# Transformer block: quantised multi-head attention, then a top-two mixture of experts

A Trainium2 kernel in raw Bass, and a series of changes to it. Each change is traced through the code, then its result is given.

The attention part normalises `acc` in three chunks of token tiles, turns them on TensorE, rounds them to an 8-bit float grid and widens them into `xq`. For each group of heads the weights land in `w_raw`, are centred in place, and are split into a high and a low part in `w_ring`, so that float32r matmuls keep precision. A software pipeline over groups and batch elements then projects, normalises heads, takes the softmax and accumulates the output projection in `acc`. The expert part routes each token to two experts, runs slots of gathered rows and scatters the sums. Each engine has its own program, and named semaphores counted upwards order every hand-over between engines.

## The inputs

The reference program's inputs, by name, type and shape:

~~~text
x: float32 [4, 256, 256]
ctx_2048: float32 [4, 256, 256]
g_xattn: float32 [1]
g_ffn: float32 [1]
L0_xattn_ln_w: float32 [256]
L0_xattn_ln_b: float32 [256]
L0_xattn_wq: float32 [2048, 256]
L0_xattn_wq_scale: float32 []
L0_xattn_q_in_scale: float32 [256]
L0_xattn_wqx: float32 [2048, 256]
L0_xattn_wqx_scale: float32 []
L0_xattn_qx_in_scale: float32 [256]
L0_xattn_wk: float32 [1024, 256]
L0_xattn_wk_scale: float32 []
L0_xattn_k_in_scale: float32 [256]
L0_xattn_wv: float32 [1024, 256]
L0_xattn_wv_scale: float32 []
L0_xattn_v_in_scale: float32 [256]
L0_xattn_w_kv_x: float32 [2048, 256]
L0_xattn_qln_w: float32 [128]
L0_xattn_qln_b: float32 [128]
L0_xattn_kln_w: float32 [128]
L0_xattn_kln_b: float32 [128]
L0_xattn_qxln_w: float32 [128]
L0_xattn_qxln_b: float32 [128]
L0_xattn_kxln_w: float32 [128]
L0_xattn_kxln_b: float32 [128]
L0_xattn_wproj: float32 [256, 4096]
L0_xattn_proj_w_scale: float32 []
L0_xattn_proj_in_scale: float32 []
L0_xattn_proj_smooth: float32 [4096]
L0_ffn_w_gate: float32 [256, 8]
L0_ffn_w1: float32 [8, 256, 512]
L0_ffn_w3: float32 [8, 256, 512]
L0_ffn_w2: float32 [8, 512, 256]
~~~

## The kernel

This version passes the check below. Parts that the changes do not touch are left out, as marked.

~~~python
from contextlib import ExitStack
import concourse.bass as bass
from concourse import mybir
P = 128
F32, F32R = mybir.dt.float32, mybir.dt.float32r
BF16, F16, I16 = mybir.dt.bfloat16, mybir.dt.float16, mybir.dt.int16
ALU = mybir.AluOpType
ACT = mybir.ActivationFunctionType
AX = mybir.AxisListType.X
EPS = 1e-5
FP8_MAX = 448.0
GRID = 2.0 ** -8
CLIP = FP8_MAX * GRID
ROUND7 = 1.5 * 2.0 ** 23 * 2.0 ** 7
WHOLE = 1.5 * 2.0 ** 23
C_LNW, C_LNB, C_INS, C_HLN, C_SMOOTH, C_SCAL = 0, 2, 4, 12, 20, 52
N_COLS = 60
S_WQ, S_WQX, S_WK, S_WV, S_PROJ, S_PIN, S_GX, S_GF = range(8)
def attention(nc, x, ctxT, wT, wkvT, wpT, cols, eye, acc, attn_gate, ident, col, half, spare, row_norm):
    B, S, H = x.shape
    T = B * S
    NT = T // P
    KT = H // P
    ST = S // P
    D = P
    G = 8
    BLK = 8 * D
    NC_C = 6
    HC = 2 * S
    es = ExitStack()
    with es:
        def sb(name, shape, dt=F32):
            return es.enter_context(nc.sbuf_tensor(name, shape, dt))
        def sem(name):
            return es.enter_context(nc.semaphore(name))
        def bank(name):
            return es.enter_context(nc.psum_tensor(name, [P, 512], F32))
# ... lines 38 to 46 left out
        QN = 2 * ST * NC_C * D
# ... lines 48 to 50 left out
        ctx_lo = sb("ctx_lo", [P, KT, T], F32R)
        w_raw = spare[:].rearrange("p (k c) -> p k c", k=KT)
        x1 = spare[:].rearrange("p (t h) -> p t h", t=NT)
        x1_stat6 = sb("x1_stat6", [P, NT, 6])
        x1_mv = sb("x1_mv", [P, NT, 2])
        x1_rstd = sb("x1_rstd", [P, NT])
        w_sum = sb("w_sum", [P, KT, NC_C])
        w_scale = sb("w_scale", [P, KT, 8])
        w_mean = sb("w_mean", [P, KT, NC_C])
        w_ring = sb("w_ring", [P, 2, 2, KT, BLK], F32R)
        wp_raw = sb("wp_raw", [P, 4, H])
# ... lines 62 to 79 left out
        y_bf = sb("y_bf", [P, 2, 2 * S], BF16)
        y16 = sb("y16", [P, 2, 2 * S], F16)
        cq = sb("cq", [P, 2, 2, 2 * S], F32R)
        gate = sb("gate", [P, 4])
        pj_a, pj_b = bank("pj_a"), bank("pj_b")
        s_bank = [bank("s_0"), bank("s_1")]
        t_bank = [bank("t_0"), bank("t_1")]
        o_bank, acc_bank = bank("o_bank"), bank("acc_bank")
        cols_loaded = sem("cols_loaded")
        x_loaded = [sem(f"x_loaded_{c}") for c in range(3)]
        ctx_loaded = [sem(f"ctx_loaded_{c}") for c in range(3)]
        w_loaded, wp_loaded = sem("w_loaded"), sem("wp_loaded")
        consts_ready, ln_stats, ln_chain, ln_rstd = sem("consts_ready"), sem("ln_stats"), sem("ln_chain"), sem("ln_rstd")
        z_ready, zt_done = sem("z_ready"), sem("zt_done")
        xq_y, xq_clip, xq_grid, xq_ready = sem("xq_y"), sem("xq_clip"), sem("xq_grid"), sem("xq_ready")
        first_centred = sem("first_centred")
        ln_shift_part, ln_shift = sem("ln_shift_part"), sem("ln_shift")
        ctx_hi_done, ctx_split = sem("ctx_hi_done"), sem("ctx_split")
        w_summed, w_centred = sem("w_summed"), sem("w_centred")
        w_hi_done, w_ready = sem("w_hi_done"), sem("w_ready")
        wp_hi_done, wp_ready = sem("wp_hi_done"), sem("wp_ready")
        pj_done, stats_ready, var_eps, rstd_ready, normq_done, normkv_done = (
            sem("pj_done"), sem("stats_ready"), sem("var_eps"), sem("rstd_ready"),
            sem("normq_done"), sem("normkv_done"))
        tq_done, aff_done, qhi_done, khi_done, ksplit_done, qsplit_done, xsplit_done = (
            sem("tq_done"), sem("aff_done"), sem("qhi_done"), sem("khi_done"), sem("ksplit_done"),
            sem("qsplit_done"), sem("xsplit_done"))
        scores_done, max_done, exp_done, rsum_ready, probs_ready = (
            sem("scores_done"), sem("max_done"), sem("exp_done"), sem("rsum_ready"), sem("probs_ready"))
        pt_done, pthi_done, ptlo_done = sem("pt_done"), sem("pthi_done"), sem("ptlo_done")
        pv_done, o_read, clip_done, grid_done, cq_done = (
# ... lines 111 to 113 left out
        x1_stats, x1_mean, x1_eps, x1_rstd_ready = sem("x1_stats"), sem("x1_mean"), sem("x1_eps"), sem("x1_rstd_ready")
        act_gate, w_meaned, w_scales_ready = sem("act_gate"), sem("w_meaned"), sem("w_scales_ready")
        ones_set, inverted = sem("ones_set"), sem("inverted")
        pool_gate, sync_gate, var_eps0 = sem("pool_gate"), sem("sync_gate"), sem("var_eps0")
        W_DMAS = 6
        U = B * G
# ... lines 120 to 123 left out
        def input_tile(n):
            c = min(n // 8, 2)
            i, w = n - 8 * c, (chunks[c][1] - chunks[c][0]) * P
            typ, k = (i // KT, i % KT) if c < 2 else (i % 4, i // 4)
            if c < 2:
                src = t_bank[c][:, k * w:(k + 1) * w]
                y, y_int = (homes[c].bitcast(d)[:, i * w:(i + 1) * w] for d in (BF16, F16))
            else:
                src = t_bank[k][:]
                home = (y_bf, y16)[i % 2]
                y, y_int = (home[:, i // 2 % 2, :].bitcast(d) for d in (BF16, F16))
            to = xq[:, typ, k, chunks[c][0] * P:chunks[c][1] * P]
            return c, typ * KT + k, src, y, y_int, to
# ... lines 137 to 148 left out
        def _(sp):
# ... lines 150 to 152 left out
            def load_w(g):
                for blk, src, at, n in ((0, wq_v, g * 2 * D, 2), (2, wq_v, g * 2 * D + 2 * G * D, 2),
                                        (4, wq_v, g * D + 4 * G * D, 1), (7, wq_v, g * D + 5 * G * D, 1),
                                        (5, wkv_v, g * D, 1), (6, wkv_v, g * D + G * D, 1)):
                    sp.dma_start(w_raw[:, :, blk * D:(blk + n) * D],
                                 src[:, :, bass.ds(at, n * D)]).then_inc(w_loaded, 16)
            def load_wp(g):
# ... lines 160 to 188 left out
        def _(pe):
            def project_q(v, par, b, st, to=pj_a, free=None):
                n = 2 * v + st if free is None else free
                t0 = (b * ST + st) * P
                if above(n, 0):
                    pe.wait_ge(normq_done, n)
                for typ, c0 in ((0, 0), (1, 2 * D)):
                    for i, (k, part) in enumerate(((0, 0), (0, 1), (1, 0), (1, 1))):
                        m = pe.matmul(to[:, c0:c0 + 2 * D], xq[:, typ, k, t0:t0 + P],
                                      w_ring[:, par, part, k, c0:c0 + 2 * D], start=i == 0, stop=i == 3)
                m.then_inc(pj_done, 1)
            def project_kv(v, par, b, st, to=pj_b, free=None):
                n = 2 * v + st if free is None else free
                t0 = (b * ST + st) * P
                if above(n, 0):
                    pe.wait_ge(normkv_done, n)
                for typ, c0, o0 in ((2, 4 * D, 0), (3, 7 * D, 3 * D)):
                    for i, (k, part) in enumerate(((0, 0), (0, 1), (1, 0), (1, 1))):
                        pe.matmul(to[:, o0:o0 + D], xq[:, typ, k, t0:t0 + P],
                                  w_ring[:, par, part, k, c0:c0 + D], start=i == 0, stop=i == 3)
                trio = [(k, c, part) for k in range(KT) for c, part in ((ctx_hi, 0), (ctx_hi, 1), (ctx_lo, 0))]
                for i, (k, c, part) in enumerate(trio):
                    m = pe.matmul(to[:, D:3 * D], c[:, k, t0:t0 + P], w_ring[:, par, part, k, 5 * D:7 * D],
                                  start=i == 0, stop=i == len(trio) - 1)
                m.then_inc(pj_done, 1)
            def scores(u, b, a, st):
                f = 4 * u + 2 * a + st
                if st == 0 and a == 0:
                    pe.wait_ge(ksplit_done, u + 1)
                    pe.wait_ge(qsplit_done, u + 1)
                if st == 0 and a == 1:
                    pe.wait_ge(xsplit_done, u + 1)
                if above(f, 1):
                    pe.wait_ge(exp_done, f - 1)
                kc = 2 * HC + a * S
                for h in range(2):
                    qc = a * HC + h * S + st * P
                    for i, (l, r) in enumerate(((qk_hi, qk_hi), (qk_hi, qk_lo), (qk_lo, qk_hi))):
                        m = pe.matmul(s_bank[st][:, h * S:(h + 1) * S], l[:, b % 2, qc:qc + P],
                                      r[:, b % 2, kc:kc + S], start=i == 0, stop=i == 2)
                m.then_inc(scores_done, 1)
# ... lines 230 to 277 left out
            def turn_input(c):
# ... lines 279 to 281 left out
                for k in range(KT):
                    for j, t in enumerate(range(*chunks[c])):
                        to = t_bank[c][:, (k * 2 + j) * P:(k * 2 + j + 1) * P] if c < 2 else t_bank[k][:, j * P:(j + 1) * P]
                        m = pe.transpose(to, acc[:, t, k * P:(k + 1) * P], ident[:])
                m.then_inc(zt_done, 1)
            pe.wait_ge(cols_loaded, 32)
            turn_input(0)
            turn_input(1)
            pe.wait_ge(xq_ready, 8)
            pe.wait_ge(w_ready, 1)
            for n in range(2):
                project_q(0, 0, 0, n, early_banks[n][0], 0)
                if n == 0:
                    pe.wait_ge(ctx_split, 1)
                project_kv(0, 0, 0, n, early_banks[n][1], 0)
            pe.wait_ge(xq_ready, 16)
            pe.wait_ge(ctx_split, 2)
            project_q(1, 0, 1, 0, o_bank, 0)
            project_kv(1, 0, 1, 0, acc_bank, 0)
            turn_input(2)
            turn_heads(0, 0, 0, s_bank[0])
            turn_heads(0, 0, 1, s_bank[1])
            turn_heads(0, 0, 2, pj_b)
            project_q(1, 0, 1, 1, pj_a, 1)
            scores(0, 0, 0, 0)
            scores(0, 0, 0, 1)
            pe.wait_ge(aff_done, 3)
            project_kv(1, 0, 1, 1, pj_b, 1)
            pe.wait_ge(xq_y, 20)
            turn_probs(0, 0, 0)
            scores(0, 0, 1, 0)
            scores(0, 0, 1, 1)
            turn_probs(0, 0, 1)
            pe.wait_ge(xq_ready, 24)
            pe.wait_ge(ctx_split, 3)
            project_q(2, 0, 2, 0, o_bank, 3)
            project_kv(2, 0, 2, 0, acc_bank, 3)
            turn_heads(1, 1, 0)
            turn_heads(1, 1, 1)
            project_q(2, 0, 2, 1, pj_a, 4)
            project_kv(2, 0, 2, 1, pj_b, 4)
            pe.wait_ge(normq_done, 5)
            values(0, 0, 0)
            turn_heads(1, 1, 2)
            def step(g, par, b):
                u = 4 * g + b
                gv, pv, bv = later(g, par, b, 2)
                bh = later(g, par, b, 1)[2]
                g1, p1, b1 = later(g, par, b, -1)
                g2, p2, b2 = later(g, par, b, -2)
                if above(u, 0):
                    turn_probs(u - 1, 1, 0)
                scores(u, b, 0, 0)
                scores(u, b, 0, 1)
                if below(u + 1):
                    turn_heads(u + 1, bh, 0)
                if below(u + 2):
                    if bv == 0:
                        pe.wait_ge(w_ready, gv + 1)
                    project_q(u + 2, pv, bv, 0)
                if above(u, 0):
                    turn_probs(u - 1, 1, 1)
                if below(u + 2):
                    project_kv(u + 2, pv, bv, 0)
                if above(u, 1):
                    out_project(g2, p2, b2, u - 2, 1)
                if above(u, 0):
                    values(u - 1, b1, 1)
                turn_probs(u, 0, 0)
                if below(u + 1):
                    turn_heads(u + 1, bh, 1)
                scores(u, b, 1, 0)
                scores(u, b, 1, 1)
                turn_probs(u, 0, 1)
                if below(u + 2):
                    project_q(u + 2, pv, bv, 1)
                    project_kv(u + 2, pv, bv, 1)
                values(u, b, 0)
                if above(u, 0):
                    out_project(g1, p1, b1, u - 1, 0)
                if below(u + 1):
                    turn_heads(u + 1, bh, 2)
# ... lines 364 to 371 left out
        def _(act):
# ... lines 373 to 377 left out
            def square_kv(v, b, st, src=pj_b):
                act.wait_ge(pj_done, 2 * (2 * v + st) + 2)
                for j in range(2):
                    act.activation(sq_junk[:, 4 + j, :], src[:, j * D:(j + 1) * D], ACT.Square, scale=float(D) ** -0.5,
                                   accum_out=ssq[:, st, 4 + j:5 + j])
                if st == 0 and above(v, B - 1):
                    act.wait_ge(pv_done, 2 * v - 2 * B + 2)
                act.copy(v_hi[:, b, st, :], src[:, 2 * D:4 * D]).then_inc(stats_ready, 1)
# ... lines 386 to 404 left out
                m.then_inc(aff_done, 1)
            def smooth(g, u, a):
                n = 2 * u + a
                act.wait_ge(pv_done, n + 1)
                if not isinstance(n, int):
                    act.sem_inc(act_gate, 1)
                if above(n, 1):
                    act.wait_ge(clip_done, n - 1)
                    if not isinstance(n, int):
                        act.sem_inc(act_gate, 1)
                for h in range(2):
                    m = act.activation(y_bf[:, a, h * S:(h + 1) * S], o_bank[:, h * S:(h + 1) * S], ACT.Copy,
                                       scale=inv_smooth[:, bass.ds(g * 2 + a * 16 + h, 1)])
                m.then_inc(o_read, 1)
            def weights_hi(g, par, c):
                if g == 0:
                    act.wait_ge((w_centred, first_centred)[c // 2], 1)
                else:
                    act.wait_ge(w_centred, 2 * g + c // 2)
                if c == 0 and g > 1:
                    act.wait_ge(pj_done, 16 * (g - 1))
                k, c0 = c // 2, (c % 2) * BLK // 2
                act.copy(w_ring[:, par, 0, k, c0:c0 + BLK // 2], w_raw[:, k, c0:c0 + BLK // 2]).then_inc(w_hi_done, 1)
            act.wait_ge(cols_loaded, 32)
            act.activation(gate[:, 0:1], col[:, C_SCAL + S_GX:C_SCAL + S_GX + 1], ACT.Tanh).then_inc(gated, 1)
            def affine_in(n):
                c, col_i, src, to, _, _ = input_tile(n)
                act.wait_ge(zt_done, c + 1)
                if n >= 20:
                    act.wait_ge(xq_ready, n - 3)
                act.activation(to, src, ACT.Identity, scale=in_scale[:, col_i:col_i + 1],
                               bias=in_shift[:, col_i:col_i + 1]).then_inc(xq_y, 1)
            def split_ctx(c):
                act.wait_ge(ctx_loaded[c], 16)
# ... lines 439 to 489 left out
            def prepare(g, b, place):
                if g + 1 < G and b < 2:
                    c = 2 * b + place if g > 0 else (b - 1) * 9 + 2 * place
                    for n in ((c,) if g > 0 else (c, c + 1)):
                        if 0 <= n < 4:
                            weights_hi(g + 1, (g + 1) % 2, n)
            def step(g, par, b):
                u = 4 * g + b
                bv = (b + 2) % B
                g1 = later(g, par, b, -1)[0]
                affine(u, 2)
                if above(u, 0):
                    probs_hi(u - 1, 1, 0)
                prepare(g, b, 0)
                if below(u + 1):
                    affine(u + 1, 0)
                if above(u, 0):
                    exps(u, 0, 0)
                    probs_hi(u - 1, 1, 1)
                if below(u + 2):
                    square_q(u + 2, 0)
                    square_kv(u + 2, bv, 0)
                if above(u, 0):
                    exps(u, 0, 1)
                prepare(g, b, 1)
                if above(u, 0):
                    smooth(g1, u - 1, 1)
                probs_hi(u, 0, 0)
                if below(u + 1):
                    affine(u + 1, 1)
                probs_hi(u, 0, 1)
                exps(u, 1, 0)
                if below(u + 2):
                    square_q(u + 2, 1)
                    square_kv(u + 2, bv, 1)
                exps(u, 1, 1)
                smooth(g, u, 0)
# ... lines 527 to 531 left out
        def _(dve):
            def head_bc(r, n):
                return r.rearrange("p (n o) -> p n o", o=1).broadcast_to([P, n, D])
            def normalise_q(v, b, st, src=pj_a):
                dve.wait_ge(rstd_ready, 2 * v + st + 1)
                dve.tensor_tensor(qn[:, b % 2, st, 0:4 * D].rearrange("p (n d) -> p n d", d=D),
                                  src[:].rearrange("p (n d) -> p n d", d=D), head_bc(rstd[:, st, 0:4], 4),
                                  ALU.mult).then_inc(normq_done, 1)
            def normalise_kv(v, b, st, src=pj_b):
                dve.wait_ge(rstd_ready, 2 * v + st + 1)
                dve.tensor_tensor(qn[:, b % 2, st, 4 * D:6 * D].rearrange("p (n d) -> p n d", d=D),
                                  src[:, 0:2 * D].rearrange("p (n d) -> p n d", d=D),
                                  head_bc(rstd[:, st, 4:6], 2), ALU.mult)
                dve.tensor_tensor(v_lo[:, b, st, :], src[:, 2 * D:4 * D], v_hi[:, b, st, :].bitcast(F32),
                                  ALU.subtract).then_inc(normkv_done, 1)
            def split_heads(u, b, i):
                c = slice(*((0, HC), (2 * HC, 3 * HC), (HC, 2 * HC))[i])
                if i == 1:
                    dve.wait_ge(aff_done, 3 * u + 2)
                    dve.tensor_copy(qk_hi[:, b % 2, c], qk[:, c]).then_inc(khi_done, 1)
                    dve.wait_ge(khi_done, u + 1)
                else:
                    dve.wait_ge(qhi_done, 2 * u + 1 + i // 2)
                dve.tensor_tensor(qk_lo[:, b % 2, c], qk[:, c], qk_hi[:, b % 2, c].bitcast(F32),
                                  ALU.subtract).then_inc((qsplit_done, ksplit_done, xsplit_done)[i], 1)
# ... lines 557 to 560 left out
            def row_sum(u, a, st):
                dve.wait_ge(exp_done, 4 * u + 2 * a + st + 1)
                dve.reciprocal(rsum[:, st, :], psumm[:, st, :]).then_inc(rsum_ready, 1)
# ... lines 564 to 568 left out
            def quantise(u, a):
# ... lines 570 to 575 left out
                dve.tensor_scalar(y16[:, a, :].bitcast(I16), y16[:, a, :].bitcast(I16), ROUND7, -ROUND7,
                                  ALU.add, ALU.add).then_inc(grid_done, 1)
            def accumulate(u, b):
                dve.wait_ge(out_done, u + 1)
                a = acc[:, b * ST:(b + 1) * ST, :].rearrange("p s h -> p (s h)")
                if u < B:
                    dve.tensor_copy(a, acc_bank[:]).then_inc(acc_read, 1)
                else:
                    dve.tensor_tensor(a, acc_bank[:], a, ALU.add).then_inc(acc_read, 1)
            def x1_tiles(b):
                tiles = range(b * ST, (b + 1) * ST)
# ... lines 587 to 589 left out
                for t in tiles:
                    dve.scalar_tensor_tensor(x1[:, t, :], acc[:, t, :], attn_gate[:, 0:1], x1[:, t, :],
                                             ALU.mult, ALU.add).then_inc(x1_ready, 1)
                for t in tiles:
                    dve.wait_ge(x1_ready, t + 1)
# ... lines 595 to 603 left out
            def sum_weights(g, k):
                dve.wait_ge(w_loaded, 16 * W_DMAS * (g + 1))
                dve.tensor_reduce(w_sum[:, k], w_raw[:, k, 0:NC_C * D].rearrange("p (n d) -> p n d", d=D), AX,
                                  ALU.add).then_inc(w_summed, 1)
                dve.wait_ge(w_summed, KT * g + (1 - k if g == 0 else k) + 1)
                dve.tensor_scalar(w_mean[:, k], w_sum[:, k], -1.0 / D, None, ALU.mult).then_inc(w_meaned, 1)
            def centre_weights(g, k, blocks):
                dve.wait_ge(w_meaned, KT * g + (1 - k if g == 0 else k) + 1)
                for n in blocks:
                    w = w_raw[:, k, n * D:(n + 1) * D]
                    if n < NC_C:
                        m = dve.tensor_scalar(w, w, w_mean[:, k, n:n + 1], w_scale[:, k, n:n + 1], ALU.add, ALU.mult)
                    else:
                        m = dve.tensor_scalar(w, w, w_scale[:, k, n:n + 1], None, ALU.mult)
                if n == 7:
                    m.then_inc(w_centred, 1)
            def weights_lo(g, par, c):
                dve.wait_ge(w_hi_done, 4 * g + ((c + 2) % 4 if g == 0 else c) + 1)
                k, c0 = c // 2, (c % 2) * BLK // 2
                m = dve.tensor_tensor(w_ring[:, par, 1, k, c0:c0 + BLK // 2], w_raw[:, k, c0:c0 + BLK // 2],
                                      w_ring[:, par, 0, k, c0:c0 + BLK // 2].bitcast(F32), ALU.subtract)
                if c == (1 if g == 0 else 3):
                    m.then_inc(w_ready, 1)
            def row_stats(c):
                tiles = range(*chunks[c])
                dve.wait_ge(x_loaded[c], 16)
                for t in tiles:
                    dve.bn_stats(stat6[:, t, :], acc[:, t, :]).then_inc(ln_chain, 1)
                dve.wait_ge(ln_chain, tiles[-1] + 1)
                for t in tiles:
                    m = dve.bn_aggr(mv[:, t, :], stat6[:, t, :])
                m.then_inc(ln_stats, 1)
            def row_normalise(c):
                dve.wait_ge(ln_rstd, c + 1)
                for t in range(*chunks[c]):
                    m = dve.tensor_scalar(acc[:, t, :], acc[:, t, :], mv[:, t, 0:1], lnr[:, t:t + 1], ALU.subtract, ALU.mult)
                m.then_inc(z_ready, 1)
# ... lines 641 to 644 left out
            def round_in(n):
                to = input_tile(n)[4].bitcast(I16)
                dve.wait_ge(xq_clip, n + 1)
                dve.tensor_scalar(to, to, ROUND7, -ROUND7, ALU.add, ALU.add).then_inc(xq_grid, 1)
            def quantise_in(first, last):
                for n in range(first, last):
                    clip_in(n)
                    if n > first:
                        round_in(n - 1)
                round_in(last - 1)
            def ctx_rest(c):
                dve.wait_ge(ctx_hi_done, c + 1)
                t = slice(chunks[c][0] * P, chunks[c][1] * P)
                dve.tensor_tensor(ctx_lo[:, :, t], ctx_raw[:, :, t], ctx_hi[:, :, t].bitcast(F32),
                                  ALU.subtract).then_inc(ctx_split, 1)
            dve.memset(half[:], -0.5).then_inc(ones_set, 1)
            dve.memset(w_scale[:], 1.0).then_inc(ones_set, 1)
            row_stats(0)
            dve.wait_ge(cols_loaded, 32)
            dve.reciprocal(inv_in[:], col[:, C_INS:C_INS + 8]).then_inc(inverted, 1)
            dve.reciprocal(inv_smooth[:], col[:, C_SMOOTH:C_SMOOTH + 32]).then_inc(inverted, 1)
            for i in range(4):
                dve.tensor_scalar(head_w[:, 2 * i:2 * i + 2], col[:, C_HLN + 2 * i:C_HLN + 2 * i + 2],
                                  float(D) ** -0.5 if i < 2 else 1.0, None, ALU.mult)
            dve.wait_ge(inverted, 2)
            dve.tensor_scalar(inv_smooth[:], inv_smooth[:], GRID, None, ALU.mult)
            for i in range(4):
                v = inv_in[:, i * KT:(i + 1) * KT]
                dve.scalar_tensor_tensor(in_scale[:, i * KT:(i + 1) * KT], v, GRID, col[:, C_LNW:C_LNW + KT], ALU.mult, ALU.mult)
                m = dve.scalar_tensor_tensor(in_shift[:, i * KT:(i + 1) * KT], v, GRID, col[:, C_LNB:C_LNB + KT],
                                             ALU.mult, ALU.mult)
            m.then_inc(consts_ready, 1)
            row_normalise(0)
            row_stats(1)
            dve.wait_ge(ones_set, 2)
            for i, blks in enumerate(((0, 1), (2, 3), (4,), (7,))):
                for n in blks:
                    m = dve.tensor_tensor(w_scale[:, :, n], col[:, C_INS + i * KT:C_INS + (i + 1) * KT],
                                          col[:, C_SCAL + i:C_SCAL + i + 1].broadcast_to([P, KT]), ALU.mult)
            m.then_inc(w_scales_ready, 1)
            sum_weights(0, 1)
            sum_weights(0, 0)
            dve.wait_ge(w_scales_ready, 1)
            centre_weights(0, 0, (0, 1, 2, 3, 4, 5, 7))
            quantise_in(0, 8)
            row_normalise(1)
            weights_lo(0, 0, 2)
            weights_lo(0, 0, 3)
            weights_lo(0, 0, 0)
            weights_lo(0, 0, 1)
            ctx_rest(0)
            row_stats(2)
            quantise_in(8, 16)
            ctx_rest(1)
            normalise_q(0, 0, 0, early_banks[0][0])
            normalise_kv(0, 0, 0, early_banks[0][1])
            normalise_q(0, 0, 1, early_banks[1][0])
            normalise_kv(0, 0, 1, early_banks[1][1])
            ctx_rest(2)
            split_heads(0, 0, 0)
            split_heads(0, 0, 1)
            split_heads(0, 0, 2)
            quantise_in(16, 18)
            row_max(0, 0, 0)
            row_max(0, 0, 1)
            quantise_in(18, 20)
            row_sum(0, 0, 0)
            normalise_q(1, 1, 0, early_banks[2][0])
            normalise_kv(1, 1, 0, early_banks[2][1])
            quantise_in(20, 24)
            row_sum(0, 0, 1)
            probs_lo(0, 0, 0)
            row_max(0, 1, 0)
            row_max(0, 1, 1)
            normalise_q(1, 1, 1)
            normalise_kv(1, 1, 1)
            probs_lo(0, 0, 1)
            row_sum(0, 1, 0)
            row_sum(0, 1, 1)
            for k in range(KT):
                sum_weights(1, k)
            centre_weights(1, 0, (0, 1, 2, 3))
            normalise_q(2, 2, 0, o_bank)
            normalise_kv(2, 2, 0, acc_bank)
            split_heads(1, 1, 0)
            split_heads(1, 1, 1)
            centre_weights(1, 0, (4, 5, 7))
            dve.wait_ge(gated, 1)
            dve.tensor_tensor(gate[:, 1:2], col[:, C_SCAL + S_PROJ:C_SCAL + S_PROJ + 1],
                              col[:, C_SCAL + S_PIN:C_SCAL + S_PIN + 1], ALU.mult).then_inc(gated, 1)
            dve.wait_ge(gated, 2)
            dve.tensor_tensor(attn_gate[:], gate[:, 0:1], gate[:, 1:2], ALU.mult).then_inc(gated, 1)
            def prepare(g, b, place):
                if b == 2 and g + 2 < G and place > 0:
                    sum_weights(g + 2, place)
                if b == 3 and g + 2 < G:
                    centre_weights(g + 2, 0, ((0, 1, 2, 3), (4, 5, 7))[place])
                if b == (1 if g == 0 else 0) and g + 1 < G:
                    centre_weights(g + 1, 1, ((0, 1, 2, 3), (4, 5, 7))[place])
            def step(g, par, b):
                u = 4 * g + b
                bv, bh = (b + 2) % B, (b + 1) % B
                prepare(g, b, 0)
                if above(u, 0):
                    quantise(u - 1, 0)
                if below(u + 1):
                    normalise_q(u + 1, bh, 1)
                if above(u, 0):
                    probs_lo(u - 1, 1, 0)
                if above(u, 0):
                    row_max(u, 0, 0)
                if below(u + 1):
                    normalise_kv(u + 1, bh, 1)
# ... lines 758 to 764 left out
                if below(u + 1):
                    split_heads(u + 1, bh, 0)
                if g + 1 < G and b == 1:
                    for c in ((0, 1) if g == 0 else (2,)):
                        weights_lo(g + 1, 1 - par, c)
                if b == 2 and g + 2 < G:
                    sum_weights(g + 2, 0)
                if above(u, 0):
# ... lines 773 to 785 left out
                if above(u, 1):
                    accumulate(u - 2, (b - 2) % B)
                    if isinstance(u, int) and u - 2 >= U - B:
                        x1_tiles(b - 2)
                        if b > 2:
                            x1_normalise(b - 3)
                if below(u + 1):
                    split_heads(u + 1, bh, 1)
                if g + 1 < G and g > 0 and b == 0:
                    for c in (0, 1):
                        weights_lo(g + 1, 1 - par, c)
                if g + 1 < G and b == 1:
                    for c in ((2, 3) if g == 0 else (3,)):
                        weights_lo(g + 1, 1 - par, c)
                row_sum(u, 1, 1)
# ... lines 801 to 813 left out
        def _(pool):
            def wait(s, value):
                pool.wait_ge(s, value)
                if not isinstance(value, int):
                    pool.sem_inc(pool_gate, 1)
            def power(v, st):
                n = 2 * v + st
                wait(stats_ready, n + 1)
                pool.tensor_scalar(rstd[:, st, 0:6], ssq[:, st, 0:6], EPS, 1.0, ALU.add, ALU.mult).then_inc(var_eps, 1)
                wait(var_eps, n + 1)
                pool.tensor_tensor(rstd[:, st, 0:6], rstd[:, st, 0:6], half[:, 0:6], ALU.pow).then_inc(rstd_ready, 1)
# ... lines 825 to 831 left out
            def heads_hi(u, b, i):
                wait(aff_done, 3 * u + i + 1)
                c = slice(i // 2 * HC, (i // 2 + 1) * HC)
                pool.tensor_scalar(qk_hi[:, b % 2, c], qk[:, c], 1.0, 1.0, ALU.mult, ALU.mult).then_inc(qhi_done, 1)
# ... lines 836 to 841 left out
            def x1_power(b):
                pool.wait_ge(x1_mean, (b + 1) * ST)
                r = x1_rstd[:, b * ST:(b + 1) * ST]
                pool.tensor_scalar(r, x1_mv[:, b * ST:(b + 1) * ST, 1], EPS, 1.0, ALU.add, ALU.mult).then_inc(x1_eps, 1)
                pool.wait_ge(x1_eps, b + 1)
                pool.tensor_tensor(r, r, half[:, 0:ST], ALU.pow).then_inc(x1_rstd_ready, 1)
# ... lines 848 to 854 left out
            def wp_lo(g, par, a):
                wait(wp_hi_done, 2 * g + a + 1)
                n = slice(2 * a, 2 * a + 2)
                m = pool.tensor_tensor(wp_ring[:, par, 1, n], wp_raw[:, n], wp_ring[:, par, 0, n].bitcast(F32),
                                       ALU.subtract)
                if a == 1:
                    m.then_inc(wp_ready, 1)
            def row_power(c):
                t = slice(*chunks[c])
                pool.wait_ge(ln_stats, c + 1)
                pool.tensor_scalar(lnr[:, t], mv[:, t, 1], 1.0 + EPS, EPS * EPS, ALU.mult, ALU.add).then_inc(var_eps0, 1)
                pool.wait_ge(var_eps0, c + 1)
                pool.tensor_tensor(lnr[:, t], lnr[:, t], half[:, t], ALU.pow).then_inc(ln_rstd, 1)
            def row_shift():
                t = slice(*chunks[2])
                pool.wait_ge(ln_rstd, 3)
                pool.tensor_tensor(ln_mr[:, t], mv[:, t, 0], lnr[:, t], ALU.mult).then_inc(ln_shift_part, 1)
                pool.wait_ge(ln_shift_part, 1)
                pool.tensor_scalar(ln_mr[:, t], ln_mr[:, t], -1.0, 1.0, ALU.mult, ALU.mult).then_inc(ln_shift, 1)
            def centre_first():
                pool.wait_ge(w_meaned, 1)
                pool.wait_ge(w_scales_ready, 1)
                for n in range(NC_C):
                    w = w_raw[:, 1, n * D:(n + 1) * D]
                    pool.tensor_scalar(w, w, w_mean[:, 1, n:n + 1], w_scale[:, 1, n:n + 1], ALU.add, ALU.mult)
                w = w_raw[:, 1, 7 * D:8 * D]
                pool.tensor_scalar(w, w, w_scale[:, 1, 7:8], 1.0, ALU.mult, ALU.mult).then_inc(first_centred, 1)
            def widen_in(n):
                y, to = input_tile(n)[4:]
                pool.wait_ge(xq_grid, n + 1)
                pool.tensor_scalar(to, y, 1.0 / GRID, 1.0, ALU.mult, ALU.mult).then_inc(xq_ready, 1)
            pool.wait_ge(ones_set, 1)
            row_power(0)
            row_power(1)
            centre_first()
            for n in range(8):
                widen_in(n)
            row_power(2)
            row_shift()
            for n in range(8, 16):
                widen_in(n)
            power(0, 0)
            pool.wait_ge(normkv_done, 1)
            power(0, 1)
            wp_hi(0, 0, 0)
            wp_hi(0, 0, 1)
            heads_hi(0, 0, 0)
            pool.wait_ge(normkv_done, 2)
            power(1, 0)
            heads_hi(0, 0, 2)
            for n in range(16, 20):
                widen_in(n)
            scale_probs(0, 0, 0)
            for n in range(20, 24):
                widen_in(n)
            scale_probs(0, 0, 1)
            pool.wait_ge(normkv_done, 3)
            power(1, 1)
            scale_probs(0, 1, 0)
            wp_lo(0, 0, 0)
            power(2, 0)
            heads_hi(1, 1, 0)
            power(2, 1)
            wp_lo(0, 0, 1)
            def step(g, par, b):
                u = 4 * g + b
                b1, bh = (b - 1) % B, (b + 1) % B
                prep = below(4 * g + 4)
                if above(u, 0):
                    scale_probs(u - 1, 1, 1)
                heads_hi(u, b, 2)
                if above(u, 0):
                    widen(u - 1, b1, 0)
                if prep:
                    if b >= 2:
                        wp_hi(g + 1, 1 - par, b - 2)
                if isinstance(u, int) and u == U - 1:
                    x1_power(0)
                if below(u + 1):
                    heads_hi(u + 1, bh, 0)
                if above(u, 0):
                    scale_probs(u, 0, 0)
                if below(u + 2):
                    power(u + 2, 0)
                if above(u, 0):
                    scale_probs(u, 0, 1)
                if above(u, 0):
                    widen(u - 1, b1, 1)
                scale_probs(u, 1, 0)
                if below(u + 2):
                    power(u + 2, 1)
                if prep:
                    if b >= 2:
                        wp_lo(g + 1, 1 - par, b - 2)
# ... lines 949 to 955 left out
def experts(nc, w_gate, w1, w3, w2, tables, out, acc, attn_gate, ident, col, half, spare, row_norm, x_hat, row_sum, SLOTS):
    NT, H = acc.shape[1:]
    E, _, I = w1.shape
    KT, IT = H // P, I // P
    TOP = 2
    CAP = 30.0
    es = ExitStack()
    with es:
        def sb(name, shape, dt=F32):
            return es.enter_context(nc.sbuf_tensor(name, shape, dt))
        def sem(name):
            return es.enter_context(nc.semaphore(name))
        def bank(name):
            return es.enter_context(nc.psum_tensor(name, [P, 512], F32))
# ... lines 970 to 1046 left out
        def loads(n, par):
            return 8 * (n - par) + 16
# ... lines 1049 to 1072 left out
        def _(pe):
# ... lines 1074 to 1136 left out
            for n in range(TOP * NT):
                for part in range(2):
                    m = pe.matmul(y_bank[1][:, 0:SLOTS], at_place[:, n, :], id_slot[:, part, n, :],
                                  start=n == 0 and part == 0, stop=n == TOP * NT - 1 and part == 1)
            m.then_inc(tokens_found, 1)
            pe.wait_ge(weighed, 1)
            for n in range(TOP * NT):
                for part in range(3):
                    m = pe.matmul(y_bank[0][:, 0:SLOTS], at_place[:, n, :], scale_slot[:, part, n, :],
                                  start=n == 0 and part == 0, stop=n == TOP * NT - 1 and part == 2)
            m.then_inc(scales_found, 1)
            pe.wait_ge(slots_known, 1)
# ... lines 1149 to 1151 left out
            def step(n, par):
                if isinstance(n, int) and n == 0:
                    pe.wait_ge(scales_known, 1)
                    pe.wait_ge(tokens_known, 1)
                if not isinstance(n, int) or n + 2 < SLOTS:
                    turn_rows(n + 2, par)
                if not isinstance(n, int) or n + 1 < SLOTS:
                    hidden(n + 1, 1 - par)
                turn_hidden(n, par)
                if least(n, 1):
                    down(n - 1, 1 - par)
# ... lines 1163 to 1185 left out
            def step(n, par):
                act.wait_ge(h_done, 2 * n + 1)
                if least(n, 2):
                    act.wait_ge(hid_ready, n - 1)
                act.activation(act_h[:, par, :], h1_bank[par][:], ACT.Silu).then_inc(silu_done, 1)
                if not isinstance(n, int) or n + 2 < SLOTS:
                    rows_turned(n + 2, par)
                act.wait_ge(ht_done, n + 1)
                if least(n, 2):
                    act.wait_ge(y_done, n - 1)
                act.copy(hidT[:, par, :], ht_bank[:]).then_inc(ht_ready, 1)
            steps(act, step)
        @block.vector
        def _(dve):
# ... lines 1200 to 1227 left out
            link(m)
            dve.tensor_tensor(chosen[:], pick[:, 0], pick[:, 1], ALU.add).then_inc(chosen_ready, 1)
            dve.wait_ge(ranked, 1)
            link(dve.tensor_scalar(slots_of[:], y_bank[0][:, NT * E:(NT + 1) * E], 1.0 / P, (P - 1) / (2.0 * P), ALU.mult, ALU.add))
# ... lines 1232 to 1260 left out
            dve.tensor_scalar(slot_token[:], y_bank[1][:, 0:SLOTS], table[:, T_ROW:T_ROW + 1], float(NT * P),
                              ALU.add, ALU.add).then_inc(tokens_known, 1)
            dve.wait_ge(f_gated, 1)
            link(dve.tensor_scalar(factor[:], top[:, :, 0:TOP].rearrange("p t j -> p j t"), fgate[:, 0:1], None, ALU.mult))
# ... lines 1265 to 1282 left out
            def step(n, par):
                dve.wait_ge(silu_done, n + 1)
                dve.wait_ge(h_done, 2 * n + 2)
                if least(n, 2):
                    dve.wait_ge(ht_done, n - 1)
                dve.tensor_tensor(hid[:, par, :], h3_bank[par][:], act_h[:, par, :], ALU.mult).then_inc(hid_ready, 1)
                if least(n, 1):
                    take_y(n - 1, 1 - par)
# ... lines 1291 to 1293 left out
        def _(pool):
# ... lines 1295 to 1301 left out
            def scatter(n, par):
# ... lines 1303 to 1305 left out
                pool.indirect_dma_start(row_sum, bass.IndirectOffsetOnAxis(ap=slot_token[:, n:n + 1], axis=0),
                                        y_sb[:, par, :], None, compute_op=ALU.add).then_inc(scattered, 16)
            for n in range(4):
                load(n, n % 2)
# ... lines 1310 to 1316 left out
def slot_count(tokens, experts):
    return (2 * tokens + experts * (P - 1)) // P
def block_kernel(nc, x, ctxT, wT, wkvT, wpT, cols, eye, w_gate, w1, w3, w2, tables, out):
    B, S, H = x.shape
    slots = slot_count(B * S, w1.shape[0])
    x_hat = nc.dram_tensor("x_hat", [B * S + P, H], F32).ap()
    row_sum = nc.dram_tensor("row_sum", [B * S + P, H], F32).ap()
    with (
        nc.sbuf_tensor("acc", [P, B * S // P, H], F32) as acc,
        nc.sbuf_tensor("attn_gate", [P, 1], F32) as attn_gate,
        nc.sbuf_tensor("ident", [P, P], F32) as ident,
        nc.sbuf_tensor("col", [P, N_COLS], F32) as col,
        nc.sbuf_tensor("half", [P, 8], F32) as half,
        nc.sbuf_tensor("spare", [P, B * S // P * H], F32) as spare,
        nc.semaphore("row_norm") as row_norm,
# ... lines 1332 to 1340 left out
def tables(np, tokens, experts):
    earlier = np.tril(np.ones((experts, experts), np.float32), -1)
    flat = [np.arange(experts), earlier.ravel(), np.arange(slot_count(tokens, experts)),
            np.tile(np.arange(0, tokens, P), 2) - tokens, np.arange(P)]
    same = np.tile(np.concatenate(flat).astype(np.float32), (P, 1))
    return np.concatenate([same, np.arange(P, dtype=np.float32)[:, None], np.triu(np.ones((P, P), np.float32), 1)], axis=1)
def kernel(**inputs):
# ... lines 1348 to 1352 left out
    def per_tile(v):
        return v.reshape(-1, P).T
    def spread(v):
        return np.broadcast_to(v.reshape(1, 1), (P, 1))
# ... lines 1357 to 1378 left out
    args = [nc.dram_tensor(k, v.shape, mybir.dt.from_np(v.dtype), kind="ExternalInput").ap() for k, v in arrays.items()]
    out = nc.dram_tensor("out", i["x"].shape, F32, kind="ExternalOutput").ap()
# ... lines 1381 to 1384 left out
~~~

## The check

Each version is built for the chip and then run in the instruction-level simulator with its race detector on. The run must end, and the outputs must be finite and agree with the reference within bounds. A version can fail by a data race (a PSUM bank conflict among them), a semaphore race, a deadlock, NaN or inf, wrong values, a read of memory that it has not written, or a refusal by the build. The simulator fills memory that was never written with NaN and refuses most reads of bytes that still belong to an earlier tile.

## Change 1, to the kernel above

~~~diff
--- before.py
+++ after.py
@@ -92,7 +92,6 @@
         consts_ready, ln_stats, ln_chain, ln_rstd = sem("consts_ready"), sem("ln_stats"), sem("ln_chain"), sem("ln_rstd")
         z_ready, zt_done = sem("z_ready"), sem("zt_done")
         xq_y, xq_clip, xq_grid, xq_ready = sem("xq_y"), sem("xq_clip"), sem("xq_grid"), sem("xq_ready")
-        first_centred = sem("first_centred")
         ln_shift_part, ln_shift = sem("ln_shift_part"), sem("ln_shift")
         ctx_hi_done, ctx_split = sem("ctx_hi_done"), sem("ctx_split")
         w_summed, w_centred = sem("w_summed"), sem("w_centred")
@@ -417,10 +416,7 @@
                                        scale=inv_smooth[:, bass.ds(g * 2 + a * 16 + h, 1)])
                 m.then_inc(o_read, 1)
             def weights_hi(g, par, c):
-                if g == 0:
-                    act.wait_ge((w_centred, first_centred)[c // 2], 1)
-                else:
-                    act.wait_ge(w_centred, 2 * g + c // 2)
+                act.wait_ge(w_centred, 2 * g + (1 - c // 2 if g == 0 else c // 2) + 1)
                 if c == 0 and g > 1:
                     act.wait_ge(pj_done, 16 * (g - 1))
                 k, c0 = c // 2, (c % 2) * BLK // 2
@@ -693,8 +689,8 @@
             weights_lo(0, 0, 0)
             weights_lo(0, 0, 1)
             ctx_rest(0)
+            quantise_in(8, 16)
             row_stats(2)
-            quantise_in(8, 16)
             ctx_rest(1)
             normalise_q(0, 0, 0, early_banks[0][0])
             normalise_kv(0, 0, 0, early_banks[0][1])
@@ -871,14 +867,14 @@
                 pool.tensor_tensor(ln_mr[:, t], mv[:, t, 0], lnr[:, t], ALU.mult).then_inc(ln_shift_part, 1)
                 pool.wait_ge(ln_shift_part, 1)
                 pool.tensor_scalar(ln_mr[:, t], ln_mr[:, t], -1.0, 1.0, ALU.mult, ALU.mult).then_inc(ln_shift, 1)
-            def centre_first():
-                pool.wait_ge(w_meaned, 1)
+            def centre(g, k):
+                pool.wait_ge(w_meaned, KT * g + (1 - k if g == 0 else k) + 1)
                 pool.wait_ge(w_scales_ready, 1)
                 for n in range(NC_C):
-                    w = w_raw[:, 1, n * D:(n + 1) * D]
-                    pool.tensor_scalar(w, w, w_mean[:, 1, n:n + 1], w_scale[:, 1, n:n + 1], ALU.add, ALU.mult)
-                w = w_raw[:, 1, 7 * D:8 * D]
-                pool.tensor_scalar(w, w, w_scale[:, 1, 7:8], 1.0, ALU.mult, ALU.mult).then_inc(first_centred, 1)
+                    w = w_raw[:, k, n * D:(n + 1) * D]
+                    pool.tensor_scalar(w, w, w_mean[:, k, n:n + 1], w_scale[:, k, n:n + 1], ALU.add, ALU.mult)
+                w = w_raw[:, k, 7 * D:8 * D]
+                pool.tensor_scalar(w, w, w_scale[:, k, 7:8], 1.0, ALU.mult, ALU.mult).then_inc(w_centred, 1)
             def widen_in(n):
                 y, to = input_tile(n)[4:]
                 pool.wait_ge(xq_grid, n + 1)
@@ -886,14 +882,12 @@
             pool.wait_ge(ones_set, 1)
             row_power(0)
             row_power(1)
-            centre_first()
-            for n in range(8):
+            centre(0, 1)
+            for n in range(16):
                 widen_in(n)
+            power(0, 0)
             row_power(2)
             row_shift()
-            for n in range(8, 16):
-                widen_in(n)
-            power(0, 0)
             pool.wait_ge(normkv_done, 1)
             power(0, 1)
             wp_hi(0, 0, 0)
~~~

This change has Pool's `centre(0, 1)` signal `w_centred` in place of `first_centred`, renumbers the waits in `weights_hi`, and moves `row_stats(2)`, `row_power(2)` and `row_shift()` later. Two things are to be checked: whether each `w_centred` value awaited in `weights_hi` implies that the half of `w_raw` it reads is centred, and whether `power(0, 0)` can complete before `row_shift()` has signalled `ln_shift`.

For g = 0 the wait in `weights_hi` is `w_centred` 1 for c = 2 and 3, which read `w_raw[:, 1]`, and 2 for c = 0 and 1, which read `w_raw[:, 0]`. Two engines raise it. Pool's `centre(0, 1)` adds one after block 7 of half 1; VectorE's `centre_weights(0, 0, (0, 1, 2, 3, 4, 5, 7))` adds one after block 7 of half 0. Pool starts on `w_meaned` 1, VectorE on `w_meaned` 2, both on `w_scales_ready` 1, and neither waits for the other's increment of `w_centred`. The value 1 can therefore be VectorE's while Pool is still rewriting `w_raw[:, 1]`, and ScalarE would copy an uncentred half. That is a semaphore race.

`power(0, 0)` waits for `stats_ready` 1, set in `square_kv` after `pj_done` 2. TensorE's first projections wait for `w_ready` 1, raised by `weights_lo(0, 0, 1)` after `w_hi_done` 4, hence after all four group 0 copies of `weights_hi`. `power(0, 0)` lies downstream of the ambiguous wait, so that wait is met first.

Verdict: it fails with a semaphore race.

Result: the version failed with a semaphore race.

~~~text
SemaphoreRace: Activation (I-5109) waits for semaphore $125 w_centred >= 1, which can be met by Pool (I-9313) (incremented it to 1) and also by DVE (I-7138) (incremented it to 2): on hardware the wait may pass after either.
~~~

## Change 2, to the kernel above

~~~diff
--- before.py
+++ after.py
@@ -294,7 +294,7 @@
                 if n == 0:
                     pe.wait_ge(ctx_split, 1)
                 project_kv(0, 0, 0, n, early_banks[n][1], 0)
-            pe.wait_ge(xq_ready, 16)
+            pe.wait_ge(xq_ready, 8)
             pe.wait_ge(ctx_split, 2)
             project_q(1, 0, 1, 0, o_bank, 0)
             project_kv(1, 0, 1, 0, acc_bank, 0)
@@ -312,7 +312,7 @@
             scores(0, 0, 1, 0)
             scores(0, 0, 1, 1)
             turn_probs(0, 0, 1)
-            pe.wait_ge(xq_ready, 24)
+            pe.wait_ge(xq_ready, 16)
             pe.wait_ge(ctx_split, 3)
             project_q(2, 0, 2, 0, o_bank, 3)
             project_kv(2, 0, 2, 0, acc_bank, 3)
~~~

This change lowers two TensorE waits on `xq_ready`, from 16 to 8 before `project_q(1, 0, 1, 0, o_bank, 0)` and from 24 to 16 before `project_q(2, 0, 2, 0, o_bank, 3)`. Two things are to be checked: whether the `xq` columns read by the first call are ordered after `widen_in(8)` to `widen_in(15)`, and whether those read by the second are ordered after `widen_in(16)` to `widen_in(23)`.

`t0 = (b * ST + st) * P`, with ST = 2, gives each batch element two token tiles, so `project_q(1, 0, 1, 0, o_bank, 0)` has t0 = 2 * 128 = 256, and its first matmul reads `xq[:, 0, 0, 256:384]`. `turn_input` packs two tiles per chunk for c < 2, so chunk 1 is columns 256 to 511. `input_tile(8)` has c = 1, typ = 0, k = 0: `widen_in(8)` writes those columns and makes the ninth increment of `xq_ready`. The lowered wait for 8 repeats the earlier one and is met by `widen_in(0)` to `widen_in(7)`. `ctx_split` 2 comes from VectorE's `ctx_rest(1)`, behind `quantise_in(8, 16)`; it implies `xq_grid` 16, which only permits Pool to start widening. With free = 0 there is no `normq_done` wait. TensorE can read `xq` before Pool has written it: a data race.

`project_q(2, 0, 2, 0, o_bank, 3)` reads from column 512, in chunk 2, whose increments carry `xq_ready` from 16 to 24. A wait for 16 covers none of them. This call is later in TensorE's program, behind `turn_probs(0, 0, 1)`, whose `probs_ready` 2 Pool raises in `scale_probs(0, 0, 1)` after `widen_in(23)`, so it is the first call's read that breaks.

Verdict: it fails with a data race.

Result: the version failed with a data race.

~~~text
RaceCondition: Single-core race (core 0)
READ(xq) without proper synchronization with prior op WRITE(xq) which is Pool instruction #29, but this READ is only synchronized with Pool instructions through #24.
Prior Instruction I-9339 :  PL TensorScalarPtr wait:S[xq_grid]>=9 out=[dt.float32r@xq_set+256:[[8192, 128], [1, 256]]] in=[dt.float16@start_set+3072:[[6912, 128], [1, 256]], 256, 1] op0=AluOpType.mult reverse0=False op1=AluOpType.mult reverse1=False apply_transpose=False is_tensor_scalar_addr=False is_scalar_tensor_tensor=False is_tensor_tensor_scan=False negate_second_output=False  update:S[xq_ready]++1
[cut]
~~~

## Change 3, to the kernel above

This one passes the check and is taken as given; later changes start from it.

~~~diff
--- before.py
+++ after.py
@@ -92,7 +92,6 @@
         consts_ready, ln_stats, ln_chain, ln_rstd = sem("consts_ready"), sem("ln_stats"), sem("ln_chain"), sem("ln_rstd")
         z_ready, zt_done = sem("z_ready"), sem("zt_done")
         xq_y, xq_clip, xq_grid, xq_ready = sem("xq_y"), sem("xq_clip"), sem("xq_grid"), sem("xq_ready")
-        first_centred = sem("first_centred")
         ln_shift_part, ln_shift = sem("ln_shift_part"), sem("ln_shift")
         ctx_hi_done, ctx_split = sem("ctx_hi_done"), sem("ctx_split")
         w_summed, w_centred = sem("w_summed"), sem("w_centred")
@@ -417,10 +416,7 @@
                                        scale=inv_smooth[:, bass.ds(g * 2 + a * 16 + h, 1)])
                 m.then_inc(o_read, 1)
             def weights_hi(g, par, c):
-                if g == 0:
-                    act.wait_ge((w_centred, first_centred)[c // 2], 1)
-                else:
-                    act.wait_ge(w_centred, 2 * g + c // 2)
+                act.wait_ge(w_centred, 2 * g + (1 - c // 2 if g == 0 else c // 2) + 1)
                 if c == 0 and g > 1:
                     act.wait_ge(pj_done, 16 * (g - 1))
                 k, c0 = c // 2, (c % 2) * BLK // 2
@@ -684,10 +680,8 @@
             m.then_inc(w_scales_ready, 1)
             sum_weights(0, 1)
             sum_weights(0, 0)
-            dve.wait_ge(w_scales_ready, 1)
-            centre_weights(0, 0, (0, 1, 2, 3, 4, 5, 7))
+            row_normalise(1)
             quantise_in(0, 8)
-            row_normalise(1)
             weights_lo(0, 0, 2)
             weights_lo(0, 0, 3)
             weights_lo(0, 0, 0)
@@ -723,12 +717,10 @@
             row_sum(0, 1, 1)
             for k in range(KT):
                 sum_weights(1, k)
-            centre_weights(1, 0, (0, 1, 2, 3))
             normalise_q(2, 2, 0, o_bank)
             normalise_kv(2, 2, 0, acc_bank)
             split_heads(1, 1, 0)
             split_heads(1, 1, 1)
-            centre_weights(1, 0, (4, 5, 7))
             dve.wait_ge(gated, 1)
             dve.tensor_tensor(gate[:, 1:2], col[:, C_SCAL + S_PROJ:C_SCAL + S_PROJ + 1],
                               col[:, C_SCAL + S_PIN:C_SCAL + S_PIN + 1], ALU.mult).then_inc(gated, 1)
@@ -739,7 +731,7 @@
                     sum_weights(g + 2, place)
                 if b == 3 and g + 2 < G:
                     centre_weights(g + 2, 0, ((0, 1, 2, 3), (4, 5, 7))[place])
-                if b == (1 if g == 0 else 0) and g + 1 < G:
+                if b == 0 and g > 0 and g + 1 < G:
                     centre_weights(g + 1, 1, ((0, 1, 2, 3), (4, 5, 7))[place])
             def step(g, par, b):
                 u = 4 * g + b
@@ -871,14 +863,14 @@
                 pool.tensor_tensor(ln_mr[:, t], mv[:, t, 0], lnr[:, t], ALU.mult).then_inc(ln_shift_part, 1)
                 pool.wait_ge(ln_shift_part, 1)
                 pool.tensor_scalar(ln_mr[:, t], ln_mr[:, t], -1.0, 1.0, ALU.mult, ALU.mult).then_inc(ln_shift, 1)
-            def centre_first():
-                pool.wait_ge(w_meaned, 1)
+            def centre(g, k):
+                pool.wait_ge(w_meaned, KT * g + (1 - k if g == 0 else k) + 1)
                 pool.wait_ge(w_scales_ready, 1)
                 for n in range(NC_C):
-                    w = w_raw[:, 1, n * D:(n + 1) * D]
-                    pool.tensor_scalar(w, w, w_mean[:, 1, n:n + 1], w_scale[:, 1, n:n + 1], ALU.add, ALU.mult)
-                w = w_raw[:, 1, 7 * D:8 * D]
-                pool.tensor_scalar(w, w, w_scale[:, 1, 7:8], 1.0, ALU.mult, ALU.mult).then_inc(first_centred, 1)
+                    w = w_raw[:, k, n * D:(n + 1) * D]
+                    pool.tensor_scalar(w, w, w_mean[:, k, n:n + 1], w_scale[:, k, n:n + 1], ALU.add, ALU.mult)
+                w = w_raw[:, k, 7 * D:8 * D]
+                pool.tensor_scalar(w, w, w_scale[:, k, 7:8], 1.0, ALU.mult, ALU.mult).then_inc(w_centred, 1)
             def widen_in(n):
                 y, to = input_tile(n)[4:]
                 pool.wait_ge(xq_grid, n + 1)
@@ -886,13 +878,12 @@
             pool.wait_ge(ones_set, 1)
             row_power(0)
             row_power(1)
-            centre_first()
-            for n in range(8):
+            centre(0, 1)
+            centre(0, 0)
+            for n in range(16):
                 widen_in(n)
             row_power(2)
             row_shift()
-            for n in range(8, 16):
-                widen_in(n)
             power(0, 0)
             pool.wait_ge(normkv_done, 1)
             power(0, 1)
@@ -914,6 +905,8 @@
             wp_lo(0, 0, 0)
             power(2, 0)
             heads_hi(1, 1, 0)
+            centre(1, 0)
+            centre(1, 1)
             power(2, 1)
             wp_lo(0, 0, 1)
             def step(g, par, b):
~~~

## Change 4, on top of change 3

~~~diff
--- before.py
+++ after.py
@@ -92,6 +92,7 @@
         consts_ready, ln_stats, ln_chain, ln_rstd = sem("consts_ready"), sem("ln_stats"), sem("ln_chain"), sem("ln_rstd")
         z_ready, zt_done = sem("z_ready"), sem("zt_done")
         xq_y, xq_clip, xq_grid, xq_ready = sem("xq_y"), sem("xq_clip"), sem("xq_grid"), sem("xq_ready")
+        first_centred = sem("first_centred")
         ln_shift_part, ln_shift = sem("ln_shift_part"), sem("ln_shift")
         ctx_hi_done, ctx_split = sem("ctx_hi_done"), sem("ctx_split")
         w_summed, w_centred = sem("w_summed"), sem("w_centred")
@@ -687,8 +688,8 @@
             weights_lo(0, 0, 0)
             weights_lo(0, 0, 1)
             ctx_rest(0)
+            quantise_in(8, 16)
             row_stats(2)
-            quantise_in(8, 16)
             ctx_rest(1)
             normalise_q(0, 0, 0, early_banks[0][0])
             normalise_kv(0, 0, 0, early_banks[0][1])
~~~

This change declares the semaphore `first_centred` again and moves VectorE's `quantise_in(8, 16)` ahead of `row_stats(2)`. Two things are to be checked: whether `quantise_in(8, 16)` can finish without any signal that depends on `row_stats(2)`, and whether the kernel's waits and increments, `weights_hi` on `w_centred` among them, are complete without any use of `first_centred`.

`affine_in(n)` for n = 8 to 15 waits for `zt_done` 2, and its `n >= 20` guard skips `xq_ready`. `turn_input(1)` raises that value from tiles of `row_normalise(1)`, earlier on VectorE, which waits for `ln_rstd` 2 from `row_power(1)`, ahead of `centre(0, 1)` on Pool. `round_in(n)` adds only `xq_clip` n + 1. `row_stats(2)` raises the third `ln_stats`, taken by `row_power(2)`, which Pool reaches after `widen_in(15)` and so after `xq_grid` 16. VectorE now produces `xq_grid` 16 and then `ln_stats` 3, the order in which Pool consumes them, so no circle forms. ScalarE's order is not printed, but the version that this change starts from passes with `row_power(2)` behind `widen_in(15)`, so nothing that leads to `xq_grid` 16 can need `row_power(2)`.

The version it starts from does not define `first_centred`, so no line of it can wait on or raise it; a declaration adds neither. The kernel above declares it too, so the number of semaphores is no larger than there. `w_centred` is complete alone: Pool's four `centre` calls raise 1 to 4 for halves 1, 0, 0, 1, as `weights_hi` awaits them. The fifth increment, VectorE's first, follows its `weights_lo` wait for `w_hi_done` 8, which needs `w_centred` 4. Both places hold.

Verdict: it passes the check.

Result: the version passed the check.
